# A change to a kernel

A Trainium2 kernel in Tile for eight cores. Each change is traced through the code before it is run; then its result is given, and at the end why.

## The reference

~~~python
import numpy as np
import jax
import jax.numpy as jnp
def _softmax(x, axis=-1):
    return jax.nn.softmax(x, axis=axis)
def _gelu(x):
    return jax.nn.gelu(x, approximate=True)
def _silu(x):
    return jax.nn.silu(x)
def _sigmoid(x):
    return jax.nn.sigmoid(x)
def _layernorm(x, axis=-1, eps=1e-5):
    m = jnp.mean(x, axis=axis, keepdims=True)
    v = jnp.var(x, axis=axis, keepdims=True)
    return (x - m) / jnp.sqrt(v + eps)
def _scatter_add(tgt, idx, src, axis=0):
    return tgt.at[idx].add(src)
def _segment_sum(src, seg, n):
    return jax.ops.segment_sum(src, seg, n)
kernel_name = 'mk_conv_seq_d1_conv_nchw128_3ff15c'
def setup_float32(seed: int = 0):
    np.random.seed(seed)
    _w = jnp.asarray
    def _rec_inputs():
        import jax
        import jax.numpy as jnp
        _gk = jax.random.key(0)
        x = -9.26e-05 + 0.9999 * jax.random.normal(jax.random.fold_in(_gk, 1), (8, 128, 192, 192), jnp.float32)
        return x
    x = _rec_inputs()
    def _L0_conv_setup():
        import jax, jax.numpy as jnp
        import numpy as np
        DN = ('NCHW', 'OIHW', 'NCHW')
        def fake_quant(x, bits):
            qmax = float(2 ** (bits - 1) - 1)
            scale = jnp.maximum(jnp.max(jnp.abs(x)) / qmax, 1e-08)
            q = jnp.clip(jnp.round(x / scale), -qmax - 1.0, qmax) * scale
            return x + jax.lax.stop_gradient(q - x)
        def qconv(x, w, b, groups, pad):
            xq = fake_quant(x, 8)
            wq = fake_quant(w, 4)
            y = jax.lax.conv_general_dilated(xq, wq, window_strides=(1, 1), padding=[(pad, pad), (pad, pad)], feature_group_count=groups, dimension_numbers=DN)
            return y + b[None, :, None, None]
        key = jax.random.key(0)
        ks = jax.random.split(key, 9)
        B, C, H, W = (8, 128, 192, 192)
        x = jax.random.normal(ks[0], (B, C, H, W), dtype=jnp.float32)
        s3 = 1.0 / np.sqrt(9.0)
        s1 = 1.0 / np.sqrt(float(C))
        w1 = jax.random.uniform(ks[1], (C, 1, 3, 3), jnp.float32, -s3, s3)
        b1 = jax.random.uniform(ks[2], (C,), jnp.float32, -s3, s3)
        p1 = jax.random.uniform(ks[3], (C, C, 1, 1), jnp.float32, -s1, s1)
        pb1 = jax.random.uniform(ks[4], (C,), jnp.float32, -s1, s1)
        w2 = jax.random.uniform(ks[5], (C, 1, 3, 3), jnp.float32, -s3, s3)
        b2 = jax.random.uniform(ks[6], (C,), jnp.float32, -s3, s3)
        p2 = jax.random.uniform(ks[7], (C, C, 1, 1), jnp.float32, -s1, s1)
        pb2 = jax.random.uniform(ks[8], (C,), jnp.float32, -s1, s1)
        return {'x': x, 'w1': w1, 'b1': b1, 'p1': p1, 'pb1': pb1, 'w2': w2, 'b2': b2, 'p2': p2, 'pb2': pb2}
    _L0_conv_all = _L0_conv_setup()
    _L0_conv_in = {k: v for k, v in _L0_conv_all.items() if k in ('w1', 'b1', 'p1', 'pb1', 'w2', 'b2', 'p2', 'pb2', )}
    del _L0_conv_all
    return {
        "x": x,
        "L0_conv_w1": _L0_conv_in["w1"],
        "L0_conv_b1": _L0_conv_in["b1"],
        "L0_conv_p1": _L0_conv_in["p1"],
        "L0_conv_pb1": _L0_conv_in["pb1"],
        "L0_conv_w2": _L0_conv_in["w2"],
        "L0_conv_b2": _L0_conv_in["b2"],
        "L0_conv_p2": _L0_conv_in["p2"],
        "L0_conv_pb2": _L0_conv_in["pb2"],
    }
def reference_float32(x, L0_conv_w1, L0_conv_b1, L0_conv_p1, L0_conv_pb1, L0_conv_w2, L0_conv_b2, L0_conv_p2, L0_conv_pb2):
    import jax
    import jax.numpy as jnp
    def _L0_conv_ref(x, w1, b1, p1, pb1, w2, b2, p2, pb2):
        import jax, jax.numpy as jnp
        import numpy as np
        DN = ('NCHW', 'OIHW', 'NCHW')
        def fake_quant(x, bits):
            qmax = float(2 ** (bits - 1) - 1)
            scale = jnp.maximum(jnp.max(jnp.abs(x)) / qmax, 1e-08)
            q = jnp.clip(jnp.round(x / scale), -qmax - 1.0, qmax) * scale
            return x + jax.lax.stop_gradient(q - x)
        def qconv(x, w, b, groups, pad):
            xq = fake_quant(x, 8)
            wq = fake_quant(w, 4)
            y = jax.lax.conv_general_dilated(xq, wq, window_strides=(1, 1), padding=[(pad, pad), (pad, pad)], feature_group_count=groups, dimension_numbers=DN)
            return y + b[None, :, None, None]
        C = x.shape[1]
        y = qconv(x, w1, b1, groups=C, pad=1)
        y = qconv(y, p1, pb1, groups=1, pad=0)
        y = jax.nn.relu(y)
        y = qconv(y, w2, b2, groups=C, pad=1)
        y = qconv(y, p2, pb2, groups=1, pad=0)
        return jax.nn.relu(y) + x
    def _gn(v, G=32, eps=1e-5):
        B_, C_, H_, W_ = v.shape
        g = v.reshape(B_, G, C_ // G, H_, W_)
        m = jnp.mean(g, axis=(2, 3, 4), keepdims=True)
        s = jnp.var(g, axis=(2, 3, 4), keepdims=True)
        return ((g - m) / jnp.sqrt(s + eps)).reshape(v.shape)
    def _ln_c(v, eps=1e-6):
        m = jnp.mean(v, axis=1, keepdims=True)
        s = jnp.var(v, axis=1, keepdims=True)
        return (v - m) / jnp.sqrt(s + eps)
    def _ln_t(v, eps=1e-5):
        m = jnp.mean(v, axis=-1, keepdims=True)
        s = jnp.var(v, axis=-1, keepdims=True)
        return (v - m) / jnp.sqrt(s + eps)
    def _to_tokens(v):
        B_, C_, H_, W_ = v.shape
        return v.reshape(B_, C_, H_ * W_).transpose(0, 2, 1)
    def _from_tokens(t, like):
        B_, C_, H_, W_ = like.shape
        return t.transpose(0, 2, 1).reshape(B_, C_, H_, W_)
    x = _L0_conv_ref(x, L0_conv_w1, L0_conv_b1, L0_conv_p1, L0_conv_pb1, L0_conv_w2, L0_conv_b2, L0_conv_p2, L0_conv_pb2)
    return x
_drawn_inputs = setup_float32
def setup_float32(seed=0):
    import zlib
    import numpy as np
    out = dict(_drawn_inputs(seed))
    spreads = {}
    factors = {'L0_conv_b1': 3.1, 'L0_conv_pb1': 7.097}
    for name, (base, spread) in spreads.items():
        noise = np.random.default_rng([zlib.crc32(name.encode()), seed]).standard_normal(out[name].shape)
        drawn = base * np.exp(spread * noise) if base else spread * noise
        out[name] = jnp.asarray(drawn.astype(out[name].dtype))
    for name, factor in factors.items():
        out[name] = (out[name] * factor).astype(out[name].dtype)
    return out
def setup_inputs():
    return {k: jnp.asarray(v).astype(jnp.bfloat16) for k, v in setup_float32(0).items()}
def reference(**inputs):
    out = reference_float32(**{k: v.astype(jnp.float32) for k, v in inputs.items()})
    return jax.tree.map(lambda v: v.astype(jnp.bfloat16), out)
~~~

## The kernel

This version passes the check below. Parts that the changes do not touch are left out, as marked.

~~~python
from contextlib import ExitStack
from concourse.kernels.custom_comms.operand import get_peer_info
from concourse.libnrt import ArmIdentity
from concourse.masks import make_identity
from concourse import mybir
DT = mybir.dt
ALU = mybir.AluOpType
AF = mybir.ActivationFunctionType
AX = mybir.AxisListType
F16, F32, BF16 = DT.float16, DT.float32, DT.bfloat16
GROUP = [list(range(8))]
OFF = 1536.0
MAGIC = 12582912.0
# ... lines 14 to 19 stand in the diff
    return {"x": (("core_a", "core_b", "hbm"), None, None, None)}
def unit_schedule():
    ready = [[5.0, 8.5]] + [[8.5 + 6.6 * s] for s in range(1, NS)]
    slots = [(0.0, ("init", w), ("w", w)) for w in range(NWS)]
    slots += [(ready[s][-1] - 2.0, ("comp", s), ("y", s)) for s in range(NS)]
    waiting = [(r, s) for s in range(NS) for r in range(1, 8)]
    stores = [(t, ("own", s, p)) for s in range(NS) for p, t in enumerate(ready[s])]
    order, owner, left, now = [], {}, {}, 0.0
    while stores or waiting:
        slots.sort()
        while waiting and slots and slots[0][0] <= now + 4.0:
            t, event, slot = slots.pop(0)
            u = waiting.pop(0)
            owner[u] = (event, slot)
            parts = ready[u[1]]
            left[u] = len(parts)
            for p, rdy in enumerate(parts):
                move = (3.6 if u[0] < 4 else 7.2) / len(parts)
                stores.append((max(t + 2.0, rdy) + move + 1.2, ("rem", u, p)))
        stores.sort()
        t, what = stores.pop(0)
        order.append(what)
        kind, u, p = what
        now = max(now, t) + 4.4 / len(ready[u if kind == "own" else u[1]])
        if kind == "rem":
            left[u] -= 1
            if not left[u]:
                slots.append((now + 1.0, ("rem", u), owner[u][1]))
    return order, owner
def kernel(tc, ins, outs):
    nc = tc.nc
    V, S, G, PE = nc.vector, nc.scalar, nc.gpsimd, nc.tensor
    x, out = ins["x"], outs[0]
    with ExitStack() as es:
        xp = es.enter_context(tc.sbuf_pool(name="xp", bufs=1))
        yp = es.enter_context(tc.sbuf_pool(name="yp", bufs=1))
        wpool = es.enter_context(tc.sbuf_pool(name="wp", bufs=1))
        tp = es.enter_context(tc.sbuf_pool(name="tp", bufs=2))
        cp = es.enter_context(tc.sbuf_pool(name="cp", bufs=1))
        pp = es.enter_context(tc.psum_pool(name="pp", bufs=1))
        xb = xp.tile([128, NS * 6144], BF16, name="x")
        xg = xb[:].rearrange("p (r c) -> p r c", c=192)
        Y = [yp.tile([128, 3, 2048], F16, name=f"y{s}") for s in range(NS)]
        wins = [wpool.tile([128, 34, PW], F16, name=f"win{i}") for i in range(2)]
        wsl = [wpool.tile([128, 6144], BF16, name=f"wsl{i}") for i in range(NWS)]
        PA = [pp.tile([128, 3, 512], F32, name=f"pa{i}") for i in range(2)]
        PB = [pp.tile([128, 512], F32, name=f"pb{i}") for i in range(2)]
        def bank(b, g):
            return PA[b][:, g, :] if g < 3 else PB[b][:]
        got = [cp.tile([1, 8, 1], F32, name=f"got{i}") for i in range(4)]
        order, owner = unit_schedule()
        units = sorted(owner, key=lambda u: (u[1], u[0]))
        cc = es.enter_context(
            tc.collective(
                replica_groups=GROUP,
                shared_outs=[g[:] for g in got] + [t[:] for t in Y] + [t[:] for t in wsl],
                sems=4 + NS + len(units) + 7,
            )
        )
        credit = cc.sems[4 : 4 + NS]
# ... lines 80 to 86 stand in the diff
        for i, nm in enumerate(("L0_conv_w1", "L0_conv_w2")):
            S.dma_start(out=wn[:, i, :], in_=ins[nm][:, :, :, :].rearrange("c o h w -> c (o h w)"))
        for i, nm in enumerate(("L0_conv_p1", "L0_conv_p2")):
            S.dma_start(out=pn[:, i, :], in_=ins[nm][:, :, :, :].rearrange("c i h w -> c (i h w)"))
# ... lines 91 to 97 stand in the diff
        def sc(w=1, dt=F32):
            ctr[0] += 1
            return cp.tile([128, w], dt, name=f"sc{ctr[0]}")
        def ident_op(out, in_, scale=1.0, bias=0.0):
            S.activation(out, in_, AF.Identity, scale=scale, bias=bias)
        acc = cp.tile([128, 2048], F16, name="acc")
        ident = cp.tile([128, 128], F16, name="ident")
        make_identity(nc, ident[:])
        identb = cp.tile([128, 128], BF16, name="identb")
        G.tensor_copy(identb[:], ident[:])
        i32 = cp.tile([128, 32], F16, name="i32")
        G.tensor_tensor(i32[:], ident[:, 0:32], ident[:, 32:64], ALU.add)
        G.tensor_tensor(i32[:], i32[:], ident[:, 64:96], ALU.add)
        G.tensor_tensor(i32[:], i32[:], ident[:, 96:128], ALU.add)
        ones = cp.tile([1, 128], F32, name="ones")
        G.memset(ones[:], 1.0)
        onesb = cp.tile([8, 128], BF16, name="onesb")
        G.memset(onesb[:], 1.0)
        sel = cp.tile([128, 4, 4, 32], BF16, name="sel")
        for t in range(4):
            G.tensor_copy(sel[:, :, t, :], ident[:].rearrange("p (g c) -> p g c", g=4))
        rowT = cp.tile([128, NS, 194], F16, name="rowT")
        rowB = cp.tile([128, NS, 194], F16, name="rowB")
        G.memset(rowT[:], OFF)
# ... lines 122 to 148 stand in the diff
        nW = [sc(4) for _ in range(2)]
# ... lines 150 to 214 stand in the diff
            while width > 256:
                width //= 2
                V.tensor_tensor(src[:, 0:width], src[:, 0:width], src[:, width : 2 * width], ALU.max)
# ... lines 218 to 224 stand in the diff
            V.tensor_reduce(res[:], PB[0][:, 128:136], AX.X, ALU.max)
            warm(4, src)
            return res
        def pow2_of(col, r_in, base, top, cap):
            t, k = sc(), sc()
            V.tensor_scalar(t[:], bsc[:, col : col + 1], r_in[:, 0:1], base, ALU.mult, ALU.add)
            V.reciprocal(t[:], t[:])
            V.tensor_scalar(t[:], t[:], top, cap, ALU.mult, ALU.min)
            V.tensor_scalar(k[:].bitcast(DT.uint32), t[:].bitcast(DT.uint32), 0x7F800000, None, ALU.bitwise_and)
            return k
        def unscale(k, s_in, col):
            u, un, rk = sc(), sc(), sc()
            V.reciprocal(rk[:], k[:])
            G.tensor_scalar(u[:], rk[:], s_in[:, 0:1], sw[:, col : col + 1], ALU.mult, ALU.mult)
            G.tensor_scalar(un[:], u[:], 1.0 / 127.0, None, ALU.mult)
            return u, un
        def next_scale(i, u, un, width):
            sn, rn, q = sc(), sc(), sc()
            M = allmax(i, acc[:], width)
            V.tensor_scalar(sn[:], M[:], un[:, 0:1], 1e-8, ALU.mult, ALU.max)
# ... lines 245 to 259 stand in the diff
            def vop(inst):
                inst.then_inc(sems["dve"], 1)
                vcount[0] += 1
                return vcount[0]
# ... lines 264 to 282 stand in the diff
                                        tile_position=(32 * g, 32 * c),
                                        skip_group_check=True,
# ... lines 285 to 303 stand in the diff
                def vmax(n):
                    V.wait_ge(sems["dve"], tmask[n])
                    m = masks[n % 2][:]
                    if n == 0:
                        tmax[n] = vop(V.tensor_copy(acc[:], m))
                    else:
                        V.wait_ge(sems["dve"], tmax[n - 1])
                        tmax[n] = vop(V.tensor_tensor(acc[:], acc[:], m, ALU.max))
                def absmask(out, in_):
                    return vop(
                        V.tensor_scalar(out.bitcast(DT.uint16), in_.bitcast(DT.uint16), 0x7FFF, None, ALU.bitwise_and)
                    )
                def waiton(v):
                    V.wait_ge(sems["dve"], v)
                NF = NW - 4
                for n in range(NF):
                    s, j = n // 3, n % 3
                    V.wait_ge(sems["pe"], 4 * (n + 1))
                    fill_v(n + 2, vop, waiton).then_inc(sems["fv"], 1)
                    if n:
                        vmax(n - 1)
                    V.wait_ge(sems["act"], 4 * (n + 1) + 4)
                    tmask[n] = absmask(masks[n % 2][:], Y[s][:, j, :])
                vmax(NF - 1)
                waiton(tmax[NF - 1])
                t = [vop(V.tensor_tensor(acc[:, 0:1024], acc[:, 0:1024], acc[:, 1024:2048], ALU.max))]
                pend = []
                def hmax(m, tm):
                    waiton(max(tm, t[0]))
                    t[0] = vop(V.tensor_tensor(acc[:, 0:1024], acc[:, 0:1024], m, ALU.max))
                for n in range(NF, NW):
                    if n + 2 < NW:
                        V.wait_ge(sems["pe"], 4 * (n + 1))
                        fill_v(n + 2, vop, waiton).then_inc(sems["fv"], 1)
                    for h in range(2):
                        V.wait_ge(sems["act"], 4 * n + 4 + 2 * h + 2)
                        m = masks[n % 2][:, 1024 * h : 1024 * h + 1024]
                        pend.append((m, absmask(m, Y[n // 3][:, n % 3, 1024 * h : 1024 * h + 1024])))
# ... lines 342 to 350 stand in the diff
            return max(0, 64 * j - 1), min(192, 64 * j + 65)
        def fill_x(eng, n, lo, hi):
            s, j, b = n // 3, n % 3, n % 2
            c0, c1 = colrange(j)
            r0, r1 = max(32 * s - 1 + lo, 0), min(32 * s - 1 + hi, 192)
            a, e = c0 - (64 * j - 1), c1 - (64 * j - 1)
            return quant(eng, wins[b][:, r0 - 32 * s + 1 : r1 - 32 * s + 1, a:e], xg[:, r0:r1, c0:c1], rx)
        def pads(eng, n):
            s, j, b = n // 3, n % 3, n % 2
            lo, hi = int(s == 0), 34 - int(s == NS - 1)
            if j == 0:
                eng.memset(wins[b][:, lo:hi, 0:1], OFF)
            if j == 2:
                eng.memset(wins[b][:, lo:hi, PW - 1 : PW], OFF)
            if s == 0:
                eng.memset(wins[b][:, 0, :], OFF)
            if s == NS - 1:
                eng.memset(wins[b][:, 33, :], OFF)
        SPLIT = 24
        for i in range(2):
            ident_op(Wp[i][:].rearrange("p g c -> p (g c)"), PA[0][:, i, :])
        ident_op(bL[:].rearrange("p g c -> p (g c)"), PA[1][:, 0, 0:16])
# ... lines 373 to 398 stand in the diff
                    PE.matmul(
                        bank(b, t - shift),
                        W[32 * t : 32 * t + 32, g, :],
                        Y[s][32 * t : 32 * t + 32, j, 512 * g : 512 * g + 512],
                        start=(g == 0),
                        stop=(g == 3),
                        tile_position=(32 * t, 0),
                        skip_group_check=True,
                    )
        with vsched():
            s1, r1, q1 = next_scale(1, u1, un1, 1024)
            k2 = pow2_of(1, r1, 113792.0, 60000.0, 0.5)
            u2, un2 = unscale(k2, s1, 1)
            V.tensor_scalar(
                Wps[:].rearrange("p g c -> p (g c)"), Wp[0][:].rearrange("p g c -> p (g c)"), k2[:, 0:1], None, ALU.mult
            )
            quant(V, Y[0][:, 0, :], Y[0][:, 0, :], q1)
            ra2, bias2 = sc(), sc()
            V.tensor_tensor(ra2[:], r1[:], rsw[:, 1:2], ALU.mult)
            V.scalar_tensor_tensor(bias2[:], bn[:, 1:2], ra2[:, 0:1], nP[:, 0:1], ALU.mult, ALU.add)
            V.tensor_scalar(bias2[:], bias2[:], k2[:, 0:1], None, ALU.mult)
            quant(V, Y[0][:, 1, :], Y[0][:, 1, :], q1)
            def c_max(n):
                y = Y[n // 3][:, n % 3, :]
                if n == 0:
                    V.tensor_copy(acc[:], y)
                else:
                    V.tensor_tensor(acc[:], acc[:], y, ALU.max)
            for n in range(NW):
                s, j, b = n // 3, n % 3, n % 2
                y = Y[s][:, j, :]
                if n > 1 and n not in (5, 11):
                    quant(G, y, y, q1)
                m = n + 3
                if m in (5, 11):
                    quant(V, Y[m // 3][:, m % 3, :], Y[m // 3][:, m % 3, :], q1)
                pw_mm(s, j, b, Wps)
                S.activation(y[:, 0:1536], PA[b][:].rearrange("p a b -> p (a b)"), AF.Relu, bias=bias2[:, 0:1])
                if n % 3 < 2 and n < 14:
                    V.tensor_scalar(y[:, 1536:2048], PB[b][:], bias2[:, 0:1], 0.0, ALU.add, ALU.max)
                else:
                    S.activation(y[:, 1536:2048], PB[b][:], AF.Relu, bias=bias2[:, 0:1])
                if n:
                    c_max(n - 1)
            c_max(NW - 1)
        def z(s, j):
            return Y[s][:, j, :].rearrange("p (r c) -> p r c", c=64)
        def fill_zmain(eng, n, lo, hi):
            s, j, b = n // 3, n % 3, n % 2
            return quant(eng, wins[b][:, 1 + lo : 1 + hi, 1:65], z(s, j)[:, lo:hi, :], q2)
        def fill_zrows(eng, n):
            s, j, b = n // 3, n % 3, n % 2
            eng.tensor_copy(wins[b][:, 0, :], rowT[:, s, 64 * j : 64 * j + 66])
            return eng.tensor_copy(wins[b][:, 33, :], rowB[:, s, 64 * j : 64 * j + 66])
        def row_b(s):
            return quant(V, rowB[:, s, 1:193].rearrange("p (j w) -> p j w", j=3), Y[s + 1][:, :, 0:64], q2)
        def row_t(s):
            return quant(V, rowT[:, s, 1:193].rearrange("p (j w) -> p j w", j=3), Y[s - 1][:, :, 1984:2048], q2)
        def fill_zcols(eng, n):
            s, j, b = n // 3, n % 3, n % 2
            if j > 0:
                quant(eng, wins[b][:, 1:33, 0:1], z(s, j - 1)[:, :, 63:64], q2)
            else:
                eng.memset(wins[b][:, 1:33, 0:1], OFF)
            if j < 2:
                quant(eng, wins[b][:, 1:33, 65:66], z(s, j + 1)[:, :, 0:1], q2)
            else:
# ... lines 466 to 486 stand in the diff
                if s + 1 < NS:
                    vop(row_b(s))
                    rows_at[0] = vop(row_t(s + 1))
            vop(fill_zmain(V, n, SPLIT, 32))
            waiton(rows_at[0])
            return fill_zrows(V, n)
        rows_at = [0]
# ... lines 494 to 500 stand in the diff
        a4, bias4 = sc(), sc()
        with vsched():
            s3, r3, q3 = next_scale(3, u3, un3, 1024)
            V.tensor_tensor(a4[:], s3[:], sw[:, 3:4], ALU.mult)
            quant(V, Y[0][:, 0, :], Y[0][:, 0, :], q3)
            V.scalar_tensor_tensor(bias4[:], nP[:, 1:2], a4[:, 0:1], bn[:, 3:4], ALU.mult, ALU.add)
            quant(V, Y[0][:, 1, :], Y[0][:, 1, :], q3)
            quant(V, Y[0][:, 2, :], Y[0][:, 2, :], q3)
            for h in range(2):
                for j in range(3):
                    b = (3 * h + j) % 2
                    pw_mm(0, j, b, Wp[1], ts=range(2 * h, 2 * h + 2), shift=2 * h)
                    tmp = tp.tile([128, 2048], BF16, name="scr")[:, 0:1024]
                    S.activation(
                        tmp, PA[b][:, 0:2, :].rearrange("p a b -> p (a b)"), AF.Relu, bias=bias4[:, 0:1], scale=a4[:, 0:1]
                    )
                    add_x(V, tmp, 0, j, 16 * h, 16 * h + 16)
                quant(V, Y[1][:, h, :], Y[1][:, h, :], q3)
            for n in range(3, NW):
                s, j, b = n // 3, n % 3, n % 2
                if n + 2 < NW:
                    y = Y[(n + 2) // 3][:, (n + 2) % 3, :]
                    quant(V, y, y, q3)
                pw_mm(s, j, b, Wp[1])
                tmp = tp.tile([128, 2048], BF16, name="scr")
                S.activation(
                    tmp[:, 0:1536], PA[b][:].rearrange("p a b -> p (a b)"), AF.Relu, bias=bias4[:, 0:1], scale=a4[:, 0:1]
                )
                S.activation(tmp[:, 1536:2048], PB[b][:], AF.Relu, bias=bias4[:, 0:1], scale=a4[:, 0:1])
                add_x(V, tmp[:], s, j, 0, 32)
        def slot_ap(slot):
            kind, i = slot
            return Y[i][:].rearrange("p a b -> p (a b)").bitcast(BF16) if kind == "y" else wsl[i][:]
        by_logical = {a.logical: a for a in (ArmIdentity(k, n=128) for k in range(128))}
        oflat = out[:, :, :, :].rearrange("b c h w -> b c (h w)")
        for arm in tc.SwitchCoreId([ENG.Pool, ENG.SP], n=128):
            rank = arm.logical % 8
            base = arm.logical - rank
            if rank == 0:
                todo = list(owner)
                def grant(events):
                    while todo and owner[todo[0]][0] in events:
                        u = todo.pop(0)
                        info = get_peer_info(arm.pa, by_logical[base + u[0]].pa)
                        cc.remote_sem_update(
                            credit[u[1]],
                            pid=info.peer_pid,
                            routing_id=info.peer_routing_id,
                            dma_engine_mask=info.peer_dma_mask & -info.peer_dma_mask,
                            release=[slot_ap(owner[u][1])],
                        )
                ms = tc.manual_schedule(engines={ENG.SP, ENG.Pool})
                ms.__enter__()
                done = {("init", w) for w in range(NWS)} | {("comp", s) for s in range(NS)}
                grant(done)
                stored = {}
                for kind, u, p in order:
# ... lines 558 to 560 left out
                    if kind == "own":
                        src = xb[:, 6144 * s + w * p : 6144 * s + w * p + w]
                    else:
                        src = slot_ap(owner[u][1])[:, w * p : w * p + w]
                        info = get_peer_info(by_logical[base + r].pa, arm.pa)
                        cc.wait_inc(arrival[u, p], info.peer_dma_mask.bit_count(), acquire=[src])
                    o = 6144 * s + w * p
                    nc.sync.dma_start(out=oflat[r, :, o : o + w], in_=src)
                    stored[kind, u] = stored.get((kind, u), 0) + 1
                    if stored[kind, u] == parts:
                        done.add((kind, u))
                        grant(done)
                assert not todo
                ms.__exit__(None, None, None)
            else:
                info = get_peer_info(arm.pa, by_logical[base].pa)
                for s in range(NS):
# ... lines 578 to 580 left out
                    for p in range(parts):
                        cc.remote_dma(
                            slot_ap(owner[rank, s][1])[:, w * p : w * p + w],
                            xb[:, 6144 * s + w * p : 6144 * s + w * p + w],
# ... lines 585 to 589 left out
~~~

## The check

Each version is built for the chip and then run in the instruction-level simulator with its race detector on. The run must end, and the outputs must be finite and agree with the reference within bounds. A version can fail by a data race, a semaphore race, a deadlock, NaN or inf, wrong values, a read of memory that it has not written, or a refusal by the build. The simulator fills memory that was never written with NaN and refuses most reads of bytes that still belong to an earlier tile. Tile gives a tile its slot at its first write; tiles of one tag take their slots in the order in which the code first writes them, while other ready work may be reordered; a deadlock over slots is found when the kernel is built.

## Change 1, to the kernel above

~~~diff
--- before.py
+++ after.py
@@ -14,6 +14,7 @@
 NS = 6
 NW = 18
 NWS = 2
+UN = 6
 PW = 66
 WIN = 34 * PW
 def input_shard_spec():
@@ -80,7 +81,7 @@
         legs = [(u, p) for u in units for p in range(2 if u[1] == 0 else 1)]
         arrival = {leg: cc.sems[4 + NS + i] for i, leg in enumerate(legs)}
         ENG = mybir.EngineType
-        vsched = lambda: tc.manual_schedule(engines={ENG.DVE})
+        vsched = lambda: tc.manual_schedule(engines={ENG.DVE, ENG.PE})
         wn = cp.tile([128, 2, 9], BF16, name="wn")
         pn = cp.tile([128, 2, 128], BF16, name="pn")
         bn = cp.tile([128, 4], BF16, name="bn")
@@ -91,7 +92,8 @@
         for i, nm in enumerate(("L0_conv_b1", "L0_conv_pb1", "L0_conv_b2", "L0_conv_pb2")):
             G.dma_start(out=bn[:, i : i + 1], in_=ins[nm][:].rearrange("(c o) -> c o", o=1))
         xflat = x[0, :, :, :].rearrange("c h w -> c (h w)")
-        pieces = [(2048 * n, 2048) for n in range(NW - 1)] + [(2048 * (NW - 1), 1024), (2048 * (NW - 1) + 1024, 1024)]
+        widths = [1024, 2048] + [3072] * 10 + [1536, 1024, 512]
+        pieces = [(sum(widths[:n]), w) for n, w in enumerate(widths)]
         for o, w in pieces:
             nc.sync.dma_start(out=xb[:, o : o + w], in_=xflat[:, o : o + w])
         ctr = [0]
@@ -122,27 +124,14 @@
         G.memset(rowB[:], OFF)
         mx = cp.tile([128, 8], BF16, name="mx")
         mxa = cp.tile([128, 8], F32, name="mxa")
-        for i in range(2):
-            V.tensor_reduce(mx[:, 2 * i : 2 * i + 1], wn[:, i, :], AX.X, ALU.max, apply_absolute_value=True)
-            V.tensor_reduce(mx[:, 2 * i + 1 : 2 * i + 2], pn[:, i, :], AX.X, ALU.max, apply_absolute_value=True)
-        V.tensor_reduce(mx[:, 4:8], bn[:].rearrange("p (a b) -> p a b", b=1), AX.X, ALU.max, apply_absolute_value=True)
         m8, m8r = cp.tile([8, 1], F32, name="m8"), cp.tile([8, 128], BF16, name="m8r")
-        PE.matmul(PB[0][0:8, 0:128], mx[:], identb[:], start=True, stop=True)
-        V.tensor_reduce(m8[:], PB[0][0:8, 0:128], AX.X, ALU.max)
-        V.tensor_scalar(m8r[:], onesb[:], m8[:, 0:1], None, ALU.mult)
-        PE.matmul(PB[1][:, 0:8], m8r[:], identb[0:8, 0:8], start=True, stop=True)
-        V.tensor_copy(mxa[:], PB[1][:, 0:8])
         sw, rsw, bsc = sc(4), sc(4), sc(4)
-        V.tensor_scalar(sw[:], mxa[:, 0:4], 1.0 / 7.0, 1e-8, ALU.mult, ALU.max)
-        V.reciprocal(rsw[:], sw[:])
-        V.tensor_tensor(bsc[:], mxa[:, 4:8], rsw[:], ALU.mult)
         wf = cp.tile([128, 2, 9], F32, name="wf")
         wq = cp.tile([128, 2, 9], F32, name="wq")
         pf = cp.tile([128, 2, 128], F32, name="pf")
         pq = cp.tile([128, 2, 128], F16, name="pq")
         bw = cp.tile([128, 4], BF16, name="bw")
         D = [cp.tile([128, 9, 32], F16, name=f"D{i}") for i in range(2)]
-        Ds = [cp.tile([128, 9, 32], F16, name=f"Ds{i}") for i in range(2)]
         Wp = [cp.tile([128, 4, 128], F16, name=f"Wp{i}") for i in range(2)]
         Wps = cp.tile([128, 4, 128], F16, name="Wps")
         bL = cp.tile([128, 4, 4], F32, name="bL")
@@ -150,65 +139,87 @@
         nP = sc(2)
         wsum, psm = sc(2), sc(2)
         prep = cp.tile([128, 4, 4, 32], F16, name="prep")
-        for i in range(2):
-            V.tensor_scalar(wf[:, i, :], wn[:, i, :], rsw[:, 2 * i : 2 * i + 1], MAGIC, ALU.mult, ALU.add)
-            V.tensor_scalar(wq[:, i, :], wf[:, i, :], MAGIC, None, ALU.subtract)
-            V.tensor_reduce(wsum[:, i : i + 1], wq[:, i, :], AX.X, ALU.add)
-            V.tensor_scalar(pf[:, i, :], pn[:, i, :], rsw[:, 2 * i + 1 : 2 * i + 2], MAGIC, ALU.mult, ALU.add)
-            V.tensor_scalar(pq[:, i, :], pf[:, i, :], MAGIC, None, ALU.subtract)
-            V.tensor_reduce(psm[:, i : i + 1], pq[:, i, :], AX.X, ALU.add)
-            G.tensor_tensor(
-                D[i][:],
-                wq[:, i, :].rearrange("p (a o) -> p a o", o=1).to_broadcast([128, 9, 32]),
-                i32[:].rearrange("p (o c) -> p o c", o=1).to_broadcast([128, 9, 32]),
-                ALU.mult,
-            )
-            G.tensor_copy(bw[:, 2 * i : 2 * i + 1], bn[:, 2 * i : 2 * i + 1])
-            G.tensor_copy(bw[:, 2 * i + 1 : 2 * i + 2], wsum[:, i : i + 1])
-            for t in range(4):
-                G.tensor_copy(prep[:, :, t, :], pq[:, i, :].rearrange("p (g c) -> p g c", g=4))
+        def weights_a():
+            for i in range(2):
+                V.tensor_reduce(mx[:, 2 * i : 2 * i + 1], wn[:, i, :], AX.X, ALU.max, apply_absolute_value=True)
+                V.tensor_reduce(mx[:, 2 * i + 1 : 2 * i + 2], pn[:, i, :], AX.X, ALU.max, apply_absolute_value=True)
+            V.tensor_reduce(mx[:, 4:8], bn[:].rearrange("p (a b) -> p a b", b=1), AX.X, ALU.max, apply_absolute_value=True)
+            PE.matmul(PB[0][0:8, 0:128], mx[:], identb[:], start=True, stop=True)
+        def weights_b():
+            V.tensor_reduce(m8[:], PB[0][0:8, 0:128], AX.X, ALU.max)
+            V.tensor_scalar(m8r[:], onesb[:], m8[:, 0:1], None, ALU.mult)
+            PE.matmul(PB[1][:, 0:8], m8r[:], identb[0:8, 0:8], start=True, stop=True)
+        def weights_c():
+            V.tensor_copy(mxa[:], PB[1][:, 0:8])
+            V.tensor_scalar(sw[:], mxa[:, 0:4], 1.0 / 7.0, 1e-8, ALU.mult, ALU.max)
+            V.reciprocal(rsw[:], sw[:])
+            V.tensor_tensor(bsc[:], mxa[:, 4:8], rsw[:], ALU.mult)
+            for i in range(2):
+                V.tensor_scalar(wf[:, i, :], wn[:, i, :], rsw[:, 2 * i : 2 * i + 1], MAGIC, ALU.mult, ALU.add)
+                V.tensor_scalar(wq[:, i, :], wf[:, i, :], MAGIC, None, ALU.subtract)
+                V.tensor_reduce(wsum[:, i : i + 1], wq[:, i, :], AX.X, ALU.add)
+                V.tensor_scalar(pf[:, i, :], pn[:, i, :], rsw[:, 2 * i + 1 : 2 * i + 2], MAGIC, ALU.mult, ALU.add)
+                V.tensor_scalar(pq[:, i, :], pf[:, i, :], MAGIC, None, ALU.subtract)
+                V.tensor_reduce(psm[:, i : i + 1], pq[:, i, :], AX.X, ALU.add)
+                G.tensor_tensor(
+                    D[i][:],
+                    wq[:, i, :].rearrange("p (a o) -> p a o", o=1).to_broadcast([128, 9, 32]),
+                    i32[:].rearrange("p (o c) -> p o c", o=1).to_broadcast([128, 9, 32]),
+                    ALU.mult,
+                )
+                G.tensor_copy(bw[:, 2 * i : 2 * i + 1], bn[:, 2 * i : 2 * i + 1])
+                G.tensor_copy(bw[:, 2 * i + 1 : 2 * i + 2], wsum[:, i : i + 1])
+                for t in range(4):
+                    G.tensor_copy(prep[:, :, t, :], pq[:, i, :].rearrange("p (g c) -> p g c", g=4))
+                for g in range(4):
+                    PE.matmul(
+                        PA[0][:, i, 128 * g : 128 * g + 128],
+                        prep[:, g, :, :].rearrange("p t c -> p (t c)"),
+                        ident[:],
+                        start=True,
+                        stop=True,
+                    )
             for g in range(4):
                 PE.matmul(
-                    PA[0][:, i, 128 * g : 128 * g + 128],
-                    prep[:, g, :, :].rearrange("p t c -> p (t c)"),
-                    ident[:],
+                    PA[1][:, 0, 4 * g : 4 * g + 4],
+                    sel[:, g, :, :].rearrange("p t c -> p (t c)"),
+                    bw[:],
                     start=True,
                     stop=True,
                 )
-        for g in range(4):
-            PE.matmul(
-                PA[1][:, 0, 4 * g : 4 * g + 4],
-                sel[:, g, :, :].rearrange("p t c -> p (t c)"),
-                bw[:],
-                start=True,
-                stop=True,
-            )
-        accb = acc[:].bitcast(BF16)
-        for n, (o, w) in enumerate(pieces):
-            s, j, q = o // 6144, o // 2048 % 3, o % 2048
-            t = Y[s][:, j, q : q + w]
-            src = xb[:, o : o + w]
-            if n % 3 == 1 or w < 2048:
-                V.tensor_scalar(t.bitcast(DT.uint16), src.bitcast(DT.uint16), 0x7FFF, None, ALU.bitwise_and)
-            else:
-                S.activation(t.bitcast(BF16), src, AF.Abs)
-            tb = t.bitcast(BF16)
-            if n == 0:
-                V.tensor_copy(accb, tb)
-            elif n < NW - 1:
-                V.tensor_tensor(accb, accb, tb, ALU.max)
-            else:
-                V.tensor_tensor(tb[:, 0:512], tb[:, 0:512], tb[:, 512:1024], ALU.max)
-                if q:
-                    t0 = Y[s][:, j, 0:512].bitcast(BF16)
-                    V.tensor_tensor(tb[:, 0:512], tb[:, 0:512], t0, ALU.max)
-                    for w in (1024, 512):
-                        V.tensor_tensor(accb[:, 0:w], accb[:, 0:w], accb[:, w : 2 * w], ALU.max)
-                    V.tensor_tensor(accb[:, 0:512], accb[:, 0:512], tb[:, 0:512], ALU.max)
         def warm(n, src):
             w = identb if src.dtype == BF16 else ident
             for _ in range(n):
-                PE.matmul(PB[1][:], w[:], src[:, 0:512], start=True, stop=True)
+                PE.matmul(PA[0][:, 0, :], w[:], src[:, 0:512], start=True, stop=True)
+        accb = wsl[0][:, 0:3072]
+        def vmax_into(lo, hi, other):
+            V.tensor_tensor(accb[:, lo:hi], accb[:, lo:hi], other, ALU.max)
+        with vsched():
+            for n, (o, w) in enumerate(pieces):
+                src = xb[:, o : o + w]
+                if n < 2:
+                    t = accb[:, o : o + w]
+                else:
+                    t = Y[o // 6144][:].rearrange("p a b -> p (a b)")[:, o % 6144 : o % 6144 + w].bitcast(BF16)
+                if n < 2 or n in (4, 8) or w in (1024, 512):
+                    V.tensor_scalar(t.bitcast(DT.uint16), src.bitcast(DT.uint16), 0x7FFF, None, ALU.bitwise_and)
+                else:
+                    S.activation(t, src, AF.Abs)
+                if n >= 2:
+                    vmax_into(0, w, t)
+                if n == 3:
+                    weights_a()
+                if n == 4:
+                    weights_b()
+                if n == 5:
+                    weights_c()
+                if n >= 10 and w > 512:
+                    warm({3072: 5, 1536: 3, 1024: 1}[w], t)
+                if n == 11:
+                    vmax_into(0, 1536, accb[:, 1536:3072])
+                if w == 1024 and n > 1:
+                    vmax_into(0, 512, accb[:, 512:1024])
+                    vmax_into(0, 512, accb[:, 1024:1536])
         def allmax(i, src, width):
             loc, one, res = cp.tile([128, 1], src.dtype, name=f"loc{i}"), cp.tile([1, 1], F32, name=f"one{i}"), sc()
             idn = ident if src.dtype == F16 else identb
@@ -218,7 +229,7 @@
             V.tensor_reduce(loc[:], src[:, 0:width], AX.X, ALU.max)
             PE.matmul(PB[0][0:1, 0:128], loc[:], idn[:], start=True, stop=True)
             V.tensor_reduce(one[:], PB[0][0:1, 0:128], AX.X, ALU.max)
-            warm(2, src)
+            warm(3, src)
             cc.remote_dma_broadcast_einops(got[i][:], one[:], remote_sem=cc.sems[i], repeat="R p f -> S p R f")
             cc.wait_inc(cc.sems[i], 16, acquire=[got[i][:]])
             PE.matmul(PB[0][:, 128:136], ones[:], got[i][:].rearrange("p r f -> p (r f)"), start=True, stop=True)
@@ -245,15 +256,30 @@
             V.reciprocal(rn[:], sn[:])
             V.tensor_tensor(q[:], rn[:], u[:], ALU.mult)
             return sn, rn, q
-        def dw_bias(i, r_in, k):
-            ra, bb = sc(), sc(4)
-            V.tensor_tensor(ra[:], r_in[:], rsw[:, 2 * i : 2 * i + 1], ALU.mult)
-            V.scalar_tensor_tensor(bb[:], bL[:, :, 2 * i], ra[:, 0:1], nW[i][:], ALU.mult, ALU.add)
-            V.tensor_scalar(bb[:], bb[:], k[:, 0:1], None, ALU.mult)
-            return bb
+        def dw_scales(i, r_in):
+            t, k, ra, bb = sc(), sc(), sc(), sc(4)
+            def steps(vop, waiton):
+                a = vop(V.tensor_tensor(ra[:], r_in[:], rsw[:, 2 * i : 2 * i + 1], ALU.mult))
+                b = vop(V.tensor_scalar(t[:], bsc[:, 2 * i : 2 * i + 1], r_in[:, 0:1], 8001.0, ALU.mult, ALU.add))
+                waiton(a)
+                a = vop(V.scalar_tensor_tensor(bb[:], bL[:, :, 2 * i], ra[:, 0:1], nW[i][:], ALU.mult, ALU.add))
+                waiton(b)
+                b = vop(V.reciprocal(t[:], t[:]))
+                waiton(b)
+                b = vop(V.tensor_scalar(t[:], t[:], 57000.0, 1.0, ALU.mult, ALU.min))
+                waiton(b)
+                b = vop(
+                    V.tensor_scalar(
+                        k[:].bitcast(DT.uint32), t[:].bitcast(DT.uint32), 0x7F800000, None, ALU.bitwise_and
+                    )
+                )
+                waiton(max(a, b))
+                return vop(V.tensor_scalar(bb[:], bb[:], k[:, 0:1], None, ALU.mult))
+            return k, bb, [t, k, ra, bb], steps
         def quant(eng, out, in_, q):
             return eng.tensor_scalar(out, in_, q[:, 0:1], OFF, ALU.mult, ALU.add)
-        def dw_stage(i, bias, fill_v, fill_g, ins_used, rows):
+        def dw_stage(i, scales, fill_v, fill_g, ins_used, rows):
+            k, bias, chain, steps = scales
             sems = {e: tc.alloc_semaphore(f"dw{i}_{e}") for e in ("pe", "act", "dve", "fv", "fg")}
             masks = [tp.tile([128, 2048], F16, name="scr") for _ in range(2)]
             vcount = [0]
@@ -264,19 +290,18 @@
             done = {}
             with tc.tile_critical(done=done):
                 S.sem_inc(sems["act"], 4)
-                V.sem_inc(sems["fv"], 1)
-                G.sem_inc(sems["fg"], 1)
-                with nc.Fori(0, NW // 2, engines=[ENG.PE], hint_back_edge=False) as it:
-                    for b in range(2):
-                        PE.wait_ge(sems["fv"], it * 2 + b)
-                        PE.wait_ge(sems["fg"], it * 2 + b)
-                        PE.wait_ge(sems["act"], it * 8 + 4 * b)
+                with nc.Fori(0, NW // UN, engines=[ENG.PE], hint_back_edge=False) as it:
+                    for w in range(UN):
+                        b = w % 2
+                        PE.wait_ge(sems["fv"], it * UN + w)
+                        PE.wait_ge(sems["fg"], it * UN + w)
+                        PE.wait_ge(sems["act"], it * 4 * UN + 4 * w)
                         for t in range(9):
                             for g in range(4):
                                 for c in range(4):
                                     mm = PE.matmul(
                                         bank(b, g)[32 * c : 32 * c + 32, :],
-                                        Ds[i][32 * g : 32 * g + 32, t, :],
+                                        D[i][32 * g : 32 * g + 32, t, :],
                                         wins[b][32 * g : 32 * g + 32, 8 * c + t // 3 : 8 * c + t // 3 + 8, t % 3 : t % 3 + 64],
                                         start=(t == 0),
                                         stop=(t == 8),
@@ -285,19 +310,26 @@
                                     )
                                 if t == 8:
                                     mm.then_inc(sems["pe"], 1)
+                V.wait_ge(sems["dve"], 0)
+                fill_v(1, vop, lambda v: V.wait_ge(sems["dve"], v)).then_inc(sems["fv"], 1)
+                S.wait_ge(sems["dve"], steps(vop, lambda v: V.wait_ge(sems["dve"], v)))
                 for n in range(NW):
                     s, j, b = n // 3, n % 3, n % 2
-                    last = n == NW - 1
                     for g in range(4):
                         S.wait_ge(sems["pe"], 4 * n + g + 1)
-                        if g == 0 and 2 <= n + 1 < NW:
+                        if g == 0 and n + 1 < NW:
                             S.wait_ge(sems["fv"], n + 1)
                             S.wait_ge(sems["fg"], n + 1)
                         S.activation(
-                            Y[s][:, j, 512 * g : 512 * g + 512], bank(b, g), AF.Identity, bias=bias[:, g : g + 1]
+                            Y[s][:, j, 512 * g : 512 * g + 512],
+                            bank(b, g),
+                            AF.Identity,
+                            bias=bias[:, g : g + 1],
+                            scale=k[:, 0:1],
                         ).then_inc(sems["act"], 1)
-                for n in range(2, NW):
-                    G.wait_ge(sems["pe"], 4 * (n - 1))
+                for n in range(1, NW):
+                    if n > 1:
+                        G.wait_ge(sems["pe"], 4 * (n - 1))
                     fill_g(n).then_inc(sems["fg"], 1)
                 tmax = {}
                 tmask = {}
@@ -342,9 +374,9 @@
                         if len(pend) > 1:
                             hmax(*pend.pop(0))
                 hmax(*pend.pop(0))
-                done[sems["pe"], 4 * NW] = [*wins, *PA, *PB, Ds[i]]
-                done[sems["act"], 4 * NW + 4] = [*Y, *PA, *PB, bias]
-                done[sems["dve"], vcount[0]] = [*Y, acc, *masks, *rows]
+                done[sems["pe"], 4 * NW] = [*wins, *PA, *PB, D[i]]
+                done[sems["act"], 4 * NW + 4] = [*Y, *PA, *PB, bias, k]
+                done[sems["dve"], vcount[0]] = [*Y, acc, *masks, *rows, *chain]
                 done[sems["fv"], NW - 1] = [*wins, *ins_used]
                 done[sems["fg"], NW - 1] = [*wins, *ins_used]
         def colrange(j):
@@ -373,26 +405,20 @@
         for i in range(2):
             ident_op(nW[i][:], bL[:, :, 2 * i + 1], scale=-OFF)
         ident_op(nP[:], psm[:], scale=-OFF)
-        for n in range(2):
-            pads(G, n)
+        pads(G, 0)
         sx, rx = sc(), sc()
         with vsched():
             Mx = allmax(0, accb, 512)
             V.tensor_scalar(sx[:], Mx[:], 1.0 / 127.0, 1e-8, ALU.mult, ALU.max)
             V.reciprocal(rx[:], sx[:])
-            k1 = pow2_of(0, rx, 8001.0, 57000.0, 1.0)
-            u1, un1 = unscale(k1, sx, 0)
-            S.activation(
-                Ds[0][:].rearrange("p a b -> p (a b)"), D[0][:].rearrange("p a b -> p (a b)"), AF.Identity, scale=k1[:, 0:1]
-            )
-            fill_x(V, 0, 0, 34)
-            bias1 = dw_bias(0, rx, k1)
-            fill_x(V, 1, SPLIT, 34)
-        fill_x(G, 1, 0, SPLIT)
+            fill_x(V, 0, 0, 26)
+        fill_x(G, 0, 26, 34)
         def fill_xg(n):
             pads(G, n)
             return fill_x(G, n, 0, SPLIT)
-        dw_stage(0, bias1, lambda n, vop, waiton: fill_x(V, n, SPLIT, 34), fill_xg, [xb, rx], [])
+        scales1 = dw_scales(0, rx)
+        dw_stage(0, scales1, lambda n, vop, waiton: fill_x(V, n, SPLIT, 34), fill_xg, [xb, rx], [])
+        u1, un1 = unscale(scales1[0], sx, 0)
         def pw_mm(s, j, b, W, ts=range(4), shift=0):
             for g in range(4):
                 for t in ts:
@@ -466,21 +492,12 @@
                 eng.memset(wins[b][:, 1:33, 65:66], OFF)
         with vsched():
             s2, r2, q2 = next_scale(2, u2, un2, 2048)
-            k3 = pow2_of(2, r2, 8001.0, 57000.0, 1.0)
-            u3, un3 = unscale(k3, s2, 2)
-            S.activation(
-                Ds[1][:].rearrange("p a b -> p (a b)"), D[1][:].rearrange("p a b -> p (a b)"), AF.Identity, scale=k3[:, 0:1]
-            )
-            fill_zmain(V, 0, 0, 32)
+            fill_zmain(V, 0, 0, 26)
             row_b(0)
             fill_zrows(V, 0)
-            bias3 = dw_bias(1, r2, k3)
-            fill_zmain(V, 1, SPLIT, 32)
-            fill_zrows(V, 1)
             row_t(1)
         fill_zcols(G, 0)
-        fill_zcols(G, 1)
-        fill_zmain(G, 1, 0, SPLIT)
+        fill_zmain(G, 0, 26, 32)
         def fill_zv(n, vop, waiton):
             s = n // 3
             if n % 3 == 0:
@@ -494,7 +511,9 @@
         def fill_zg(n):
             fill_zcols(G, n)
             return fill_zmain(G, n, 0, SPLIT)
-        dw_stage(1, bias3, fill_zv, fill_zg, [q2], [rowT, rowB])
+        scales3 = dw_scales(1, r2)
+        dw_stage(1, scales3, fill_zv, fill_zg, [q2], [rowT, rowB])
+        u3, un3 = unscale(scales3[0], s2, 2)
         def add_x(eng, tmp, s, j, lo, hi):
             xa = xg[:, 32 * s + lo : 32 * s + hi, 64 * j : 64 * j + 64]
             eng.tensor_tensor(xa, tmp.rearrange("p (r c) -> p r c", c=64), xa, ALU.add)
~~~

### Trace

1. The hunks in order.
   - `UN = 6` is new.
   - `vsched` now pins PE as well as DVE.
   - The x loads use 15 widths, from 1024 up to 3072.
   - Weight preparation moves into `weights_a/b/c`; `Ds` is gone.
   - `warm` writes `PA[0][:, 0, :]` instead of `PB[1][:]`.
   - `accb` is `wsl[0][:, 0:3072]`, and the abs-max loop is rewritten inside `vsched`.
   - `allmax` does 3 warm matmuls where it did 2.
   - `dw_bias` becomes `dw_scales`, run inside the critical section (tiles t, k, ra, bb).
   - `dw_stage` changes its loop, fills, ACT scale and `done` lists.
   - The starts of stages 0 and 1 fill only window 0; `unscale` moves after each stage.

2. Widths: 1024 + 2048 + 10·3072 + 1536 + 1024 + 512 = 36864 = 6·6144. Piece 2 starts at 3072 and piece 12 at 33792, which is 5·6144 + 3072. Pieces 12, 13 and 14 end at offsets 4608, 5632 and 6144 of Y[5]. No piece crosses an `Y[s]` edge.

3. Does the running maximum read unwritten bytes? Pieces 0 and 1 write accb 0:1024 and 1024:3072 directly. Pieces 2 to 11 fold all 3072 columns. At n=11 the upper 1536 are folded down. Piece 12 folds 0:1536. Piece 13 folds 0:1024, then 512:1024 and 1024:1536 go into 0:512. Piece 14 folds 0:512. `allmax(0, accb, 512)` sees the whole maximum, and every byte was written.

4. PE order under `vsched`: `weights_a` issues at n=3 and its result is read in `weights_b` at n=4. The second matmul is read in `weights_c` at n=5. The PE work there needs G's `prep`, which needs V's `pq`, written earlier in V's order. There is no cycle.

5. The moved `warm`: what lives in `PA[0][:, 0, :]` when it runs? `weights_c` at n=5 writes `PA[0][:, i, 128 * g : 128 * g + 128]`. For i=0 this fills all 512 columns of bank 0 of PA[0] with the first pointwise weights. Their reader is `ident_op(Wp[i][:]..., PA[0][:, i, :])`, printed after `SPLIT = 24`. That stretch lies between two hunks and is unchanged. It comes after the whole piece loop.

6. Between them the loop does `if n >= 10 and w > 512: warm({3072: 5, 1536: 3, 1024: 1}[w], t)`. It fires at n=10 (5), n=11 (5), n=12 (3) and n=13 (1). Each call is `PE.matmul(PA[0][:, 0, :], w[:], src[:, 0:512], start=True, stop=True)`, with the identity as stationary operand. A start matmul overwrites, as the Trainium skill's PSUM page says of `first_mm`. The bank therefore ends as |x| from piece 13, columns 0:512.

7. Could the copy to Wp[0] run before the warm matmuls? Tile derives its dependencies from program order. In that order the copy follows 14 overwrites of the same bank, so it is a read after the last warm write. The copy is ordered, not racing, and it gets |x|. Wp[0] is wrong on every schedule. Wp[1], in `PA[0][:, 1, :]`, is intact, and so is bL in PA[1].

8. What follows numerically? `Wps` is Wp[0]·k2, and `pw_mm` sums 4 groups g of 32 rows, 128 products, with Y near OFF = 1536. The true weights let `nP = -OFF * psm` cancel that offset; |x| does not. The mean of |x| is about 0.8, so the sum is about 128·1536·0.8 = 157000 before k2.

9. The value of k2: t = 60000 / (bsc·r1 + 113792), capped at 0.5 and cut to a power of two. The largest pb1 is about 0.088·7.097 = 0.63 and sw is about 0.0126, so bsc is about 50. With max |y| about 5, r1 is about 25. The denominator is about 115000, t is about 0.52, and k2 = 0.5. The sum times k2 is then about 78600, with a few thousand of spread.

10. The bias adds -1536·0.5·psm. psm is a sum of 128 integers in ±7, with deviation about 46, so this term is about ±35000 by channel. Roughly half of the channels therefore stand above 78600. Y is float16, with greatest finite value 65504, so `S.activation(y[:, 0:1536], ..., AF.Relu, bias=bias2...)` overflows to inf. Had the conversion clamped, the result would be finite and wrong; the Trainium skill does not say which.

11. With inf in Y, `c_max` carries it to `acc`, and `next_scale(2, ...)` makes s2 inf, r2 zero and q2 zero. `quant` then computes inf·0, which is NaN, and this enters the windows of the second depthwise stage.

12. The depthwise loop: iteration it, w stands for n = 6·it + w. PE waits fv >= n, fg >= n and act >= 4n. act begins at 4, so act >= 4n means windows 0 to n-2 are evacuated, which covers the earlier user of bank b. fv becomes 1 by the new `fill_v(1, ...)`, then n+2 by the V loop after pe >= 4(n+1). At n=17, it=2 and w=5: fv = fg = 17, which is what `done` records as NW - 1. G fills n=1 without a pe wait; window 1 has no earlier reader in the stage.

13. Is k ready for ACT's `scale=k[:, 0:1]`? V writes k, waits max(a, b), and then writes bb. ACT waits for the count of that last op, so both are complete. The scaling k·psum + k·(bL·ra + nW) equals the old form with `Ds`. In stage 1, `fill_zv(1, ...)` has rows_at 0, and `row_b(0)` was issued before the section.

14. Window 0: V writes rows 1 to 26 and G rows 26 to 34, after `pads(G, 0)`, which writes row 0; all 34 rows are covered. In stage 1 V does `fill_zmain` 0 to 26 and G 26 to 32, with columns by `fill_zcols(G, 0)`. Nothing is left unwritten.

15. `k` is read by `unscale` after the stage; it is in `chain` under `done[sems["dve"], vcount[0]]`. That closes the moved reads.

16. Weighing: one fault is certain, the warm matmuls clobbering the first pointwise weights in `PA[0][:, 0, :]` before their copy. No race, hang or refusal shows in the printed lines. The damage should show first as an overflow to inf in float16 Y, then as NaN through a zero scale. Finite wrong values are the second possibility.

Verdict before the run: it produces NaN or inf (chance of passing: 3 in 100).

### Result

The version produced NaN or inf.

~~~text
concourse.bass_interp.WorkerFailure: Worker process crashed during simulation: 1 (exit code 1), 2 (exit code 1), 3 (exit code 1), 4 (exit code 1), 5 (exit code 1), 6 (exit code 1), 7 (exit code 1), 8 (exit code 1)
Worker 1 raised bass_rust.NonfiniteError: y0_113 has 169959 nonfinite elements, 64.83421325683594%
(The other workers' errors are in this exception's `raised`, and on stderr.)
~~~

## Trying a fix

Steps 5 to 10 found it. Worker 1's y0_113 has 169959 nonfinite elements; 64.834% makes the total 262144 = 128·2048, one `Y[0][:, j, :]` slice. The warm matmuls need a bank without live data; after `weights_c` copies mxa, PB[1], the old target, is one.

~~~diff
--- before.py
+++ after.py
@@ -191,5 +191,5 @@
             w = identb if src.dtype == BF16 else ident
             for _ in range(n):
-                PE.matmul(PA[0][:, 0, :], w[:], src[:, 0:512], start=True, stop=True)
+                PE.matmul(PB[1][:], w[:], src[:, 0:512], start=True, stop=True)
         accb = wsl[0][:, 0:3072]
         def vmax_into(lo, hi, other):
~~~

PA[0] now keeps both weight blocks until `ident_op` copies them. PB[1] has its only early reader at n=5, before the first warm call at n=10, and later warm calls follow the evacuation of PB[1] in program order. No space or count changes. The remaining risk is a second fault that the overflow hid, in the rewritten depthwise stage or in the reuse of wsl[0]; the trace's checks there make it small. Chance of passing: 91 in 100.

The patched version passed the check.

The pass confirms the cause and that PB[1] is free for the warm matmuls; the patched version was not run on a chip. The patch cures the fault by giving back one line, the new warm target, and keeps the rest of the change. Two other mends were open: copying the weights out at the end of `weights_c`, before n = 10, or warming in `PA[1][:, 1, :]`, which no printed line uses at that point.

## Why change 1 failed

The deciding rule is the code's program order with the PSUM page's statement that a `first_mm` matmul overwrites: Tile orders the late copy after the last overwrite, so it keeps the copy safe from a race but does not keep the weights. In the kernel before the change `warm` wrote `PB[1][:]`, and its printed calls stood only in `allmax`, which first runs after the copy.

On a chip Wp[0] would hold |x| just the same, so the output would be wrong there too, inf or not.

The trace in hindsight. The forecast was right, and by the real cause. Steps 5 to 7 decided it, and they hold; the patched version, which changes only the bank of the warm matmuls, passed. Step 1 is false on the widths, which run from 512, not 1024, up to 3072; step 2 adds them rightly. Step 1 also miscounts the warm matmuls of `allmax`: only the call `warm(2, src)` became `warm(3, src)`, and the printed `warm(4, src)` comes on top of it both before and after the change. Step 11 is wrong that s2 simply becomes inf: `allmax` first runs `PE.matmul(PB[0][0:1, 0:128], loc[:], idn[:], start=True, stop=True)`, which already multiplies inf by the identity's zeros. None of these slips touches the verdict.

Step 10 counts channels "above 78600", about half; the limit that matters is 65504, which by a normal estimate gives about 64% and agrees with the reported share. That agreement supports k2 = 0.5, estimated in step 9. The result settles step 10's doubt for the simulator: its conversion gave non-finite values instead of clamping. The NaN of step 11 was likely not reached, since the Relu outputs already explain the message. The pass also bears out steps 12 to 15, which found no fault in the rewritten depthwise stage.

To carry over. When a scratch matmul that keeps the array busy is given another PSUM bank or called earlier, list what that bank holds at each call and check that its last reader stands before the call in program order.
